# A change to a kernel

A Trainium2 kernel in raw Bass. Each change is traced through the code before it is run; then its result is given, and at the end why.

## The inputs

From the reference program:

~~~python
kernel_name = 'mk_decoder_postln_d2_seqx_r8_3d9e60'
~~~

The reference program's inputs, by name, type and shape:

~~~text
x: float32 [4, 256, 256]
ctx_2048: float32 [4, 256, 256]
L0_attn_Wq: float32 [256, 2048]
L0_attn_Wk: float32 [256, 2048]
L0_attn_Wv: float32 [256, 2048]
L0_attn_Wo: float32 [2048, 256]
L0_xattn_decay: float32 [1, 16, 1]
L0_ffn_norm_w: float32 [256]
L0_ffn_gate_w: float32 [32, 256]
L0_ffn_w13: float32 [32, 256, 256]
L0_ffn_w2: float32 [32, 128, 256]
L0_ffn_shared_gate_w: float32 [256, 128]
L0_ffn_shared_up_w: float32 [256, 128]
L0_ffn_shared_down_w: float32 [128, 256]
L1_attn_w_q: float32 [256, 2048]
L1_attn_w_kv: float32 [256, 1024]
L1_attn_w_dense: float32 [2048, 256]
L1_xattn_Wi: float32 [768, 16]
L1_xattn_bi: float32 [16]
L1_xattn_Wf: float32 [768, 16]
L1_xattn_bf: float32 [16]
L1_xattn_ln_scale: float32 [256]
L1_ffn_gate_weight: float32 [64, 256]
L1_ffn_inv_mapping: int32 [8, 8]
L1_ffn_mask_up_W: float32 [8, 256, 8]
L1_ffn_gate_W: float32 [8, 176, 256]
L1_ffn_gate_qa: float32 [8, 8, 8, 256]
L1_ffn_gate_qb: float32 [8, 8, 176, 8]
L1_ffn_gate_scale: float32 [8, 176]
L1_ffn_up_W: float32 [8, 176, 256]
L1_ffn_up_qa: float32 [8, 8, 8, 256]
L1_ffn_up_qb: float32 [8, 8, 176, 8]
L1_ffn_up_scale: float32 [8, 176]
L1_ffn_down_W: float32 [8, 256, 176]
L1_ffn_down_qa: float32 [8, 8, 8, 176]
L1_ffn_down_qb: float32 [8, 8, 256, 8]
L1_ffn_down_scale: float32 [8, 256]
L1_ffn_sh_gate_W: float32 [352, 256]
L1_ffn_sh_up_W: float32 [352, 256]
L1_ffn_sh_down_W: float32 [256, 352]
~~~

## The kernel

This version passes the check below. Parts that the changes do not touch are left out, as marked.

~~~python
from contextlib import ExitStack
import concourse.bass as bass
from concourse import mybir
import numpy as np
P = 128
B, S, D = 4, 256, 256
T = B * S
NT = T // P
DC = D // P
QT = S // P
HALF = T // 2
H, HD = 16, 128
CAUSAL = P + S
LN_EPS = 1e-5
# ... lines 15 to 22 left out
AX = mybir.AxisListType.X
# ... lines 24 to 27 left out
class Shared:
    pass
class Memory:
# ... lines 31 to 33 left out
    def sb(self, name, shape, dt=F32):
        return self.stack.enter_context(self.nc.sbuf_tensor(name, shape, dt))
    def at(self, name, shape, address, dt=F32):
        return self.nc.alloc_sbuf_tensor_at(name, shape, dt, offset=address)
    def ps(self, name, shape, dt=F32):
        return self.stack.enter_context(self.nc.psum_tensor(name, shape, dt))
    def sem(self, name):
        if not self.sems:
            self.stack.callback(self.clear)
        self.sems.append(self.nc.alloc_semaphore(name=name))
        return self.sems[-1]
# ... lines 45 to 50 left out
        for sem in self.sems:
            self.nc.release_semaphore(sem)
def product(pe, out, left, right, start=True, stop=True):
    pe.matmul(out, left[0], right[1], start=start, stop=False)
    pe.matmul(out, left[0], right[0], start=False, stop=False)
    return pe.matmul(out, left[1], right[0], start=False, stop=stop)
def keep_clock(pe, out, square, wide, times):
    for _ in range(times):
        pe.matmul(out, square, wide, start=True, stop=True)
class Parts:
    def __init__(self, m, name, shape):
        self.h, self.l = m.sb(f"{name}_h", shape, F32R), m.sb(f"{name}_l", shape, F32R)
    def __getitem__(self, at):
        return self.h[at], self.l[at]
class NormState:
# ... lines 66 to 84 left out
    def squares(self, act, tile):
        act.wait_ge(self.centred, tile + 1)
        at_least(act, self.squared, tile - 1)
        act.activation(self.sq[:, tile % 2, :], self.t[:, tile, :], ACT.Square, bias=self.nmean[:, tile:tile + 1],
                       accum_out=self.ssq[:, tile:tile + 1]).then_inc(self.squared, 1)
    def power(self, pool, tile, eps=LN_EPS):
        pool.wait_ge(self.squared, tile + 1)
        pool.tensor_scalar(self.var[:, tile:tile + 1], self.ssq[:, tile:tile + 1], 1.0 / D, eps,
                           ALU.mult, ALU.add).then_inc(self.var_done, 1)
        pool.wait_ge(self.var_done, tile + 1)
        pool.tensor_tensor(self.rstd[:, tile:tile + 1], self.var[:, tile:tile + 1], self.k.minus_half[:, 0:1],
                           ALU.pow).then_inc(self.rstd_done, 1)
    def apply(self, dve, tile):
        dve.wait_ge(self.rstd_done, tile + 1)
        dve.tensor_scalar(self.k.x[:, tile, :], self.t[:, tile, :], self.nmean[:, tile:tile + 1],
                          self.rstd[:, tile:tile + 1], ALU.add, ALU.mult).then_inc(self.normed, 1)
class WideNormState(NormState):
# ... lines 102 to 117 left out
    def mean(self, dve, tile, eps=LN_EPS):
        one = slice(tile, tile + 1)
# ... lines 120 to 127 left out
        dve.tensor_scalar(self.scaled[:, one], self.amax[:, one], self.LEAST, None, ALU.max).then_inc(self.peaked_, 1)
# ... lines 129 to 131 left out
        dve.reciprocal(self.inv[:, one], self.scaled[:, one]).then_inc(self.inverted, 1)
# ... lines 133 to 138 left out
    def squares(self, act, tile):
        act.wait_ge(self.inverted, tile + 1)
        at_least(act, self.squared, tile - 1)
        act.activation(self.sq[:, tile % 2, :], self.t[:, tile, :], ACT.Square, scale=self.inv[:, tile:tile + 1],
                       accum_out=self.ssq[:, tile:tile + 1]).then_inc(self.squared, 1)
    def power(self, pool, tile):
        one = slice(tile, tile + 1)
        pool.wait_ge(self.prepared, tile + 1)
        pool.wait_ge(self.squared, tile + 1)
        pool.tensor_scalar(self.var[:, one], self.ssq[:, one], 1.0 / D, self.eps_part[:, one], ALU.mult, ALU.add
                           ).then_inc(self.var_done, 1)
        pool.wait_ge(self.var_done, tile + 1)
        pool.tensor_tensor(self.rstd[:, one], self.var[:, one], self.k.minus_half[:, 0:1], ALU.pow
                           ).then_inc(self.rstd_done, 1)
    def gate(self, dve, tile):
        one = slice(tile, tile + 1)
# ... lines 155 to 159 left out
        dve.tensor_tensor(self.factor[:, one], self.ok[:, one], self.inv[:, one], ALU.mult).then_inc(self.gated, 1)
    def apply(self, dve, tile):
        dve.wait_ge(self.gated, tile + 1)
        dve.wait_ge(self.rstd_done, tile + 1)
        dve.tensor_scalar(self.k.x[:, tile, :], self.t[:, tile, :], self.factor[:, tile:tile + 1],
                          self.rstd[:, tile:tile + 1], ALU.mult, ALU.mult).then_inc(self.normed, 1)
class Attend:
    PROBS = 4
    TURN, MIX, KEEP = 2, 3, 4
    def __init__(self, m, k, tag, spare):
        self.k = k
        spare = spare[:, 0:6, :].rearrange("p t d -> p (t d)")
# ... lines 172 to 205 left out
    def mix(self, pe, n, b, v):
        r = b % 2
        pe.wait_ge(self.turned_kept, n + 1)
        at_least(pe, self.mixed_kept, n - 1)
        pe.matmul(self.mix_ps[:, r, 0:S], v(0), self.probsT[:, r, 0:S], start=True, stop=False, skip_group_check=True)
        pe.matmul(self.mix_ps[:, r, P:S], v(1), self.probsT[:, r, S:CAUSAL], start=False, stop=True,
                  skip_group_check=True).then_inc(self.mixed, 1)
# ... lines 213 to 240 left out
    def keep_mixed_act(self, act, n, b, head):
        act.wait_ge(self.mixed, n + 1)
        act.activation(self.mixed_out(b, head), self.mix_ps[:, b % 2, 0:S], ACT.Copy).then_inc(self.mixed_kept, 1)
    def keep_mixed(self, dve, n, r, b, head):
        dve.wait_ge(self.mixed, n + 1)
        dve.tensor_copy(self.mixed_out(b, head), self.mix_ps[:, r, 0:S]).then_inc(self.mixed_kept, 1)
class MaskedAttend(Attend):
# ... lines 248 to 250 left out
    def scale(self, act, n, b):
# ... lines 252 to 264 left out
    def maxima(self, dve, n, b):
# ... lines 266 to 268 left out
        for i, cells in enumerate((slice(0, P), slice(P, P + S))):
            done = dve.tensor_tensor_reduce(self.probs[:, b, cells], self.score_ps[:, r, cells], self.k.mask_bf[:, cells],
                                            -1.0, 3e38, ALU.add, ALU.min, self.nmax[:, b, i:i + 1])
        done.then_inc(self.maxed, 1)
    def exps(self, act, n, b):
# ... lines 274 to 276 left out
        act.activation(self.probs[:, b, P:P + S], self.probs[:, b, P:P + S], ACT.Exp, bias=self.nmax[:, b, 1:2],
                       scale=-1.0, accum_out=self.total[:, b, 1:2]).then_inc(self.exped, 1)
def layer0_attention(nc, k, I):
    with ExitStack() as stack:
# ... lines 281 to 283 left out
        w_p = Parts(m, "a0_w", [P, 2, 2, DC, HD])
# ... lines 285 to 291 left out
        at = MaskedAttend(m, k, "a0", k.y)
        squared = m.sem("a0_squared")
        x_high, x_low = m.sem("a0_x_high"), m.sem("a0_x_low")
        w_high, w_low = m.sem("a0_w_high"), m.sem("a0_w_low")
# ... lines 296 to 312 left out
        with nc.Block() as block:
# ... lines 314 to 342 left out
            def _(pe):
                def project(h, pair, par, c):
                    what, half = CHUNKS[c]
                    if what == "v":
                        pe.wait_ge(w_in[par], 48 * (pair + 1))
                    else:
                        if h == 1:
                            pe.wait_ge(w1_low, PIECE[what] + 1)
                        else:
                            pe.wait_ge(w_low, 2 * max(h - 1, 0) + PIECE[what] + 1)
                    if h == 0:
                        pe.wait_ge(x_low, DC * (half + 1))
# ... lines 355 to 372 left out
                def mix(h, par, b):
                    if b % 2 == 0:
                        pe.wait_ge(v_kept, 2 * h + b // 2 + 1)
                    at.mix(pe, 4 * h + b, b, lambda j: v[:, par, 2 * b + j, :])
# ... lines 377 to 403 left out
            def _(dve):
# ... lines 405 to 418 left out
                for half in range(2):
                    tokens = slice(half * HALF, (half + 1) * HALF)
                    for kc in range(DC):
                        dve.wait_ge(x_high, DC * half + kc + 1)
                        dve.tensor_tensor(x_l[:, kc, tokens], k.xT[:, kc, tokens], x_h[:, kc, tokens], ALU.subtract
                                          ).then_inc(x_low, 1)
# ... lines 425 to 428 left out
                for piece in range(2):
                    dve.wait_ge(w_high, 2 + piece + 1)
# ... lines 431 to 460 left out
            def _(pool):
# ... lines 462 to 473 left out
                def cut_low(h, par):
                    for piece in range(2):
                        pool.wait_ge(w_high, 2 * h + piece + 1)
                        pool.tensor_tensor(w_p.l[:, par, piece], w[:, par, piece], w_p.h[:, par, piece], ALU.subtract
                                           ).then_inc(w_low, 1)
# ... lines 479 to 490 left out
            def _(act):
# ... lines 492 to 496 left out
                def cut_high(h, pair, par):
                    act.wait_ge(w_in[par], 48 * (pair + 1))
                    at_least(act, v_proj, 2 * (h - 1))
                    for piece in range(2):
                        act.activation(w_p.h[:, par, piece], w[:, par, piece], ACT.Copy).then_inc(w_high, 1)
                load_turns(act, k, I)
                for half in range(2):
                    tokens = slice(half * HALF, (half + 1) * HALF)
                    act.wait_ge(k.x_in[half], 16 * DC)
                    for kc in range(DC):
                        act.activation(x_h[:, kc, tokens], k.xT[:, kc, tokens], ACT.Copy).then_inc(x_high, 1)
# ... lines 508 to 531 left out
E0, TOP0, CAP, I0 = 32, 4, 2 * T * 4 // 32, 128
SLOTS = E0 * CAP
ZERO_DMAS = 4
def layer0_tail(nc, k, I):
    PAIRS = NT // 2
    with ExitStack() as stack:
# ... lines 538 to 566 left out
        step = m.sem("r_step")
# ... lines 568 to 581 left out
        with nc.Block() as block:
            @block.tensor
            def _(pe):
# ... lines 585 to 593 left out
                def turn_h(t):
                    pe.wait_ge(h_done, t + 1)
                    if t < 2:
                        pe.wait_ge(r_kept, PAIRS)
# ... lines 598 to 816 left out
def layer0_experts(nc, k, I):
    RING = 4
    with ExitStack() as stack:
# ... lines 820 to 834 left out
        w_high, w_low = m.sem("e_w_high"), m.sem("e_w_low")
# ... lines 836 to 843 left out
        with nc.Block() as block:
            @block.sync
            def _(sp):
# ... lines 847 to 870 left out
                sp.wait_ge(k.scattered, NT * TOP0 * 16)
# ... lines 872 to 884 left out
            def _(pool):
                def cut_low(e, r):
                    pool.wait_ge(w_high, e + 1)
                    pool.tensor_tensor(w13_p.l[:, r], w13[:, r], w13_p.h[:, r], ALU.subtract).then_inc(w_low, 1)
# ... lines 889 to 900 left out
            def _(pe):
# ... lines 902 to 909 left out
                def up(e, r, rnd):
                    pe.wait_ge(w_low, e + 1)
# ... lines 912 to 939 left out
            def _(act):
# ... lines 941 to 944 left out
                def cut_high(e, r, rnd):
                    act.wait_ge(w_in[r], 16 * (rnd + 1))
                    at_least(act, up_done, e - RING + 1)
                    act.activation(w13_p.h[:, r], w13[:, r], ACT.Copy).then_inc(w_high, 1)
# ... lines 949 to 987 left out
def norm_tail(block, k, ln, turn_ps, turned, extra_pe=None, pe_after=None, act_after=None, act_first=None):
# ... lines 989 to 991 left out
    def _(act):
        if act_first:
            act_first(act)
        for t in range(NT + LAG + 1):
            if t < NT:
                ln.squares(act, t)
            u = t - LAG - 1
            if u >= 0:
                act.wait_ge(turned, u + 1)
                act.activation(k.xT[:, :, u * P:(u + 1) * P],
                               turn_ps[:, u % 2, 0:D].rearrange("p (c s) -> p c s", c=DC), ACT.Copy
                               ).then_inc(k.xT_ready, 1)
# ... lines 1004 to 1008 left out
    def _(pe):
        if extra_pe:
            extra_pe(pe)
        for t in range(NT):
            pe.wait_ge(ln.normed, t + 1)
            if t >= 2:
                pe.wait_ge(k.xT_ready, base + t - 1)
# ... lines 1016 to 1018 left out
            if pe_after and t:
                pe.wait_ge(k.xT_ready, base + t)
                pe_after(pe, t - 1)
        if pe_after:
            pe.wait_ge(k.xT_ready, base + NT)
            pe_after(pe, NT - 1)
GROUPS = 4
HPG = H // GROUPS
KV = GROUPS * HD
def layer1_prefetch(act, k, I):
    act.dma_start(k.w_kv[:, :, :], I["L1_attn_w_kv"].rearrange("(c p) e -> p c e", p=P)).then_inc(k.kv_in, 16)
def layer1_loads(sp, k, I):
    sp.dma_start(k.wo1[:, :, :], I["L1_attn_w_dense"].rearrange("(h p) d -> p h d", p=P)).then_inc(k.wo1_in, 16)
    for c in range(DC):
        sp.dma_start(k.cT[:, c, :], I["ctxT"][c * P:(c + 1) * P, :]).then_inc(k.ctx1_in, 16)
    for dst, name in k.loads1:
# ... lines 1035 to 1047 stand in the diff
        fetched = k.fetched
        part = m.sem("a1_part")
        w_in = [m.sem("a1_w_in0"), m.sem("a1_w_in1")]
        w_high, w_low = m.sem("a1_w_high"), m.sem("a1_w_low")
        x_low = m.sem("a1_x_low")
# ... lines 1053 to 1098 stand in the diff
                             ).then_inc(k.ctx1_in, 16)
            @block.gpsimd
            def _(pool):
                def gather(t):
# ... lines 1103 to 1138 stand in the diff
                def job(kind, which):
                    i = number[kind, which]
                    out = job_ps[:, i % 2, :]
                    at_least(pe, job_kept, i - 1)
                    if kind == "x":
                        pe.wait_ge(ln.normed, which + 1)
                        for c in range(DC):
                            last = pe.transpose(out[:, c * P:(c + 1) * P], k.x[:, which, c * P:(c + 1) * P],
                                                k.ident[:, :])
                    elif kind == "v":
                        pe.wait_ge(k.xT_ready, xT_base + which + 1)
                        if which == 0:
                            pe.wait_ge(k.kv_in, 16)
# ... lines 1152 to 1196 stand in the diff
                        at.turn(pe, u - at.TURN, (u - at.TURN) % 4)
                    if u >= at.MIX:
                        mix(u - at.MIX)
                at.turn(pe, UNITS - 2, (UNITS - 2) % 4)
                mix(UNITS - 3)
                at.turn(pe, UNITS - 1, (UNITS - 1) % 4)
                mix(UNITS - 2)
                mix(UNITS - 1)
            @block.vector
# ... lines 1206 to 1224 stand in the diff
                    dve.tensor_tensor(x_p.l[:, :, cells], k.xT[:, :, cells], x_p.h[:, :, cells], ALU.subtract
                                      ).then_inc(x_low, 1)
                cut_low(0)
                cut_low(1)
                add(0)
                ln.apply(dve, 0)
                add(1)
# ... lines 1232 to 1249 stand in the diff
                    if u in ADD:
                        add(ADD[u])
                    if u in APPLY:
                        ln.apply(dve, APPLY[u])
                    if u in LOW:
                        low(LOW[u])
                at.divide(dve, UNITS - 1, (UNITS - 1) % 4)
                for u in range(UNITS - at.KEEP, UNITS):
                    step, head, b = of(u)
                    at.keep_mixed(dve, u, u % 2, b, head)
            @block.scalar
            def _(act):
                def keep(kind, which):
                    i = number[kind, which]
                    from_ = job_ps[:, i % 2, :]
                    act.wait_ge(job_done, i + 1)
                    if kind == "x":
                        cells = slice(which * P, (which + 1) * P)
                        both = from_[:, 0:D].rearrange("p (c s) -> p c s", c=DC)
# ... lines 1269 to 1284 stand in the diff
                                              scale=HD ** -0.5)
# ... lines 1286 to 1296 stand in the diff
                ln.squares(act, 0)
# ... lines 1298 to 1317 stand in the diff
                        ln.squares(act, SQUARE[u])
                at.keep_turned(act, UNITS - 2, (UNITS - 2) % 4)
                at.keep_turned(act, UNITS - 1, (UNITS - 1) % 4)
def layer1_project(nc, k, I):
    WO_CUTS, CUTS = 4, 2
    HEADS_W, HEADS_C = H // WO_CUTS, H // CUTS
    CUT_ORDER = (("w", 0), ("c", 0), ("w", 1), ("w", 2), ("c", 1), ("w", 3))
    with ExitStack() as stack:
        m = Memory(nc, stack)
        y_ps = m.ps("p1_y_ps", [P, 2, 512])
        turn_ps = m.ps("p1_turn_ps", [P, 2, 512])
        ln = NormState(m, k, "ln_d")
        wo_h = m.at("p1_wo_h", [P, H, D], k.kT1_at, F32R)
        wo_l = m.at("p1_wo_l", [P, H, D], k.kT1_at + 4 * H * D, F32R)
        first_h = m.at("p1_first_h", [P, H, P], k.y_at, F32R)
        rounded = m.at("p1_rounded", [P, H, T], k.ctxT_at, F32R)
# ... lines 1334 to 1336 left out
        high, low = m.sem("p1_high"), m.sem("p1_low")
# ... lines 1338 to 1340 left out
        def tokens(t):
            return slice(t * P, (t + 1) * P)
        def heads_w(i):
            return slice(i * HEADS_W, (i + 1) * HEADS_W)
        def heads_c(i):
            return slice(i * HEADS_C, (i + 1) * HEADS_C)
# ... lines 1347 to 1350 left out
        with nc.Block() as block:
            @block.tensor
            def _(pe):
                def turn(t):
                    pe.wait_ge(ln.normed, t + 1)
                    if t >= 2:
                        pe.wait_ge(k.xT_ready, base + t - 1)
# ... lines 1358 to 1366 left out
                for t in range(1, NT):
                    at_least(pe, ln.summed, t - 1)
                    for h in range(H):
                        if h % HEADS_C == 0:
                            pe.wait_ge(low, CUTS * (t - 1) + h // HEADS_C + 1)
# ... lines 1372 to 1379 left out
            def _(dve):
                def cut_low(t, i):
                    dve.wait_ge(high, CUTS * (t - 1) + i + 1)
                    dve.tensor_tensor(low_of(t, heads_c(i)), k.ctxT[:, heads_c(i), tokens(t)], high_of(t, heads_c(i)),
                                      ALU.subtract).then_inc(low, 1)
                for what, i in CUT_ORDER:
# ... lines 1386 to 1389 left out
                    dve.tensor_tensor(wo_l[:, heads_w(i), :], k.wo[:, heads_w(i), :], wo_h[:, heads_w(i), :],
                                      ALU.subtract).then_inc(wo_low, 1)
                for t in range(NT):
# ... lines 1393 to 1401 left out
                    if t in (2, 4):
                        dve.wait_ge(c_high, t // 2)
                        dve.tensor_tensor(k.c_p.l[:, t // 2 - 1, :], k.cT[:, t // 2 - 1, :], k.c_p.h[:, t // 2 - 1, :],
                                          ALU.subtract).then_inc(c_low, 1)
# ... lines 1406 to 1410 left out
            def _(act):
                def cut_high(t, i):
                    if t >= 2:
                        act.wait_ge(projected, t - 1)
                    act.activation(high_of(t, heads_c(i)), k.ctxT[:, heads_c(i), tokens(t)], ACT.Copy).then_inc(high, 1)
                def keep_turned(t):
                    act.wait_ge(turned, t + 1)
                    act.activation(k.xT[:, :, tokens(t)], turn_ps[:, t % 2, 0:D].rearrange("p (c s) -> p c s", c=DC),
                                   ACT.Copy).then_inc(k.xT_ready, 1)
# ... lines 1420 to 1425 left out
                for t in range(NT):
# ... lines 1427 to 1435 left out
                    if t in (0, 2):
                        act.wait_ge(k.ctx1_in, k.ctx1_loads)
                        act.activation(k.c_p.h[:, t // 2, :], k.cT[:, t // 2, :], ACT.Copy).then_inc(c_high, 1)
# ... lines 1439 to 1441 left out
LH, LW = 16, 16
# ... lines 1443 to 1450 left out
    of_x, c, half = n // (2 * STACKS), n // 2 % STACKS, n % 2
    return (k.x_stack if of_x else k.key_stack)[:, c, half * HALF:(half + 1) * HALF]
def layer1_gates(nc, k, I):
    with ExitStack() as stack:
# ... lines 1455 to 1462 left out
        x_p = Parts(m, "g_x", [P, DC, T])
# ... lines 1464 to 1466 left out
        x_high, x_low = m.sem("g_x_high"), m.sem("g_x_low")
        stacked, kept_a, kept_v = m.sem("g_stacked"), m.sem("g_kept_a"), m.sem("g_kept_v")
        gates = m.sem("g_gates")
        step = m.sem("g_step")
# ... lines 1471 to 1482 left out
        with nc.Block() as block:
            @block.tensor
            def _(pe):
                pe.wait_ge(k.ctx1_in, k.ctx1_loads)
                pe.wait_ge(k.xT_ready, k.xT_count)
# ... lines 1488 to 1497 left out
                for n in range(4 * STACKS):
# ... lines 1499 to 1501 left out
                    if n == 2 * STACKS:
                        pe.wait_ge(x_low, DC)
# ... lines 1504 to 1509 left out
                for n, (rows, done) in enumerate(((g, g_done), (least, least_done))):
                    pe.wait_ge(done, 1)
# ... lines 1512 to 1516 left out
            def _(act):
                act.wait_ge(k.spread_in, 16)
                act.wait_ge(k.xT_ready, k.xT_count)
                for c in range(DC):
                    act.activation(x_p.h[:, c, :], k.xT[:, c, :], ACT.Copy).then_inc(x_high, 1)
# ... lines 1522 to 1525 left out
                act.activation(e[:, :], mag[:, :], ACT.Exp, scale=-1.0).then_inc(e_done, 1)
# ... lines 1527 to 1535 left out
            def _(dve):
# ... lines 1537 to 1545 left out
                for c in range(DC):
                    dve.wait_ge(x_high, c + 1)
                    dve.tensor_tensor(x_p.l[:, c, :], k.xT[:, c, :], x_p.h[:, c, :], ALU.subtract).then_inc(x_low, 1)
# ... lines 1549 to 1592 left out
class HeadNorm:
    STEPS = 12
# ... lines 1595 to 1605 left out
        self.step = m.sem("hn_step")
# ... lines 1607 to 1613 left out
    def power(self, pool, b):
        pool.wait_ge(self.var_done, b + 1)
        pool.tensor_tensor(self.rstd[:, b % 2, :], self.var[:, b % 2, :], self.k.minus_half[:, 0:1].to_broadcast([P, NQ]), ALU.pow
                           ).then_inc(self.rstd_done, 1)
    def do(self, dve, b, i):
# ... lines 1619 to 1622 left out
        if i == 0:
            dve.wait_ge(self.raw_kept, GROUPS_B * (b + 1))
            done = dve.scalar_tensor_tensor(self.rnorm[:, :, :], self.raw[:, :, :, LW], -1.0, self.raw[:, :, :, LW],
                                            ALU.mult, ALU.max)
        elif i == 1:
            done = dve.tensor_tensor(self.norm[:, :, :], self.rnorm[:, :, :], k.least[:, :, heads], ALU.max)
        elif i == 2:
            done = dve.tensor_scalar(self.normed[:, :, :], self.norm[:, :, :], 1e-6, None, ALU.add)
        elif i == 3:
            done = dve.reciprocal(self.rnorm[:, :, :], self.normed[:, :, :])
        elif i == 4:
# ... lines 1634 to 1637 left out
            done = dve.tensor_reduce(self.by_head(self.hsum), self.hv, AX, ALU.add)
        elif i == 5:
            done = dve.tensor_scalar(self.nmu[:, :], self.hsum[:, :], -1.0 / LW, None, ALU.mult)
        elif i == 6:
            done = dve.tensor_tensor(hc, self.hv, self.wide(self.nmu), ALU.add)
        elif i == 7:
            done = dve.tensor_tensor(self.sq, hc, hc, ALU.mult)
        elif i == 8:
            done = dve.tensor_reduce(self.by_head(self.ssq), self.sq, AX, ALU.add)
# ... lines 1647 to 1650 left out
        elif i == 10:
            dve.wait_ge(self.rstd_done, b + 1)
            done = dve.tensor_tensor(self.hs, hc, self.wide(rstd), ALU.mult)
        else:
            done = dve.tensor_tensor(k.h[:, QT * b:QT * (b + 1), :],
# ... lines 1656 to 1658 left out
        done.then_inc(self.step, 1)
    def residual(self, dve, t):
        k, ln = self.k, self.k.ln_e
# ... lines 1662 to 1665 left out
class TokenTurn:
    def __init__(self, k, m, tag, banks, first):
        self.k, self.banks, self.first = k, banks, first
        self.base = k.xT_count - first
        self.turned = m.sem(f"{tag}_turned")
    def turn(self, pe, t):
# ... lines 1672 to 1674 left out
        if t - self.first >= len(self.banks):
            pe.wait_ge(k.xT_ready, self.base + t + 1 - len(self.banks))
# ... lines 1677 to 1679 left out
    def keep(self, act, t):
        k = self.k
        act.wait_ge(self.turned, t - self.first + 1)
        bank = self.banks[(t - self.first) % len(self.banks)]
        act.activation(k.xT[:, :, t * P:(t + 1) * P], bank[:, 0:D].rearrange("p (c s) -> p c s", c=DC), ACT.Copy
                       ).then_inc(k.xT_ready, 1)
EARLY = NT // 2
def layer1_lstm(nc, k, I):
# ... lines 1688 to 1690 left out
    with ExitStack() as stack:
        m = Memory(nc, stack)
        hn, ln = k.hn, k.ln_e
# ... lines 1694 to 1716 left out
        with nc.Block() as block:
# ... lines 1718 to 1729 left out
            def _(pe):
# ... lines 1731 to 1755 left out
                def mix(G):
                    b, g = divmod(G, GROUPS_B)
                    pe.wait_ge(C_done, GROUP * (G + 1))
                    at_least(pe, hT_kept, G)
                    if g == 0:
                        pe.wait_ge(v_ready, b + 1)
                    for q, j in ((0, 0), (1, 0), (1, 1)):
                        for i in range(GROUP):
                            h = GROUP * g + i
                            cells = C[:, h % (2 * GROUP), (q + j) * P:(q + j + 1) * P]
                            last = pe.matmul(hT_ps[i * VW:(i + 1) * VW, q * P:(q + 1) * P], v_b[:, j, h, :], cells,
                                             start=j == 0, stop=j == q, tile_position=(0, i * VW))
                    last.then_inc(mixed, 1)
# ... lines 1769 to 1777 left out
                for n in range(LH * B):
# ... lines 1779 to 1781 left out
                    G = n // GROUP - 1
# ... lines 1783 to 1795 left out
            def _(act):
# ... lines 1797 to 1808 left out
                for n in range(LH * B):
# ... lines 1810 to 1818 left out
                    G = n // GROUP - 2
# ... lines 1820 to 1877 left out
def layer1_route(nc, k, I):
    with ExitStack() as stack:
        m = Memory(nc, stack)
        hn, ln = k.hn, k.ln_e
# ... lines 1882 to 1927 left out
        step = m.sem("s_step")
# ... lines 1929 to 1937 left out
        with nc.Block() as block:
# ... lines 1939 to 1944 left out
            def _(pe):
                x_base = k.xT_count - NT
                def logits(half, ts):
                    pe.wait_ge(k.xT_ready, x_base + ts[-1] + 1)
# ... lines 1949 to 1963 left out
                def turn_dense(half):
                    pe.wait_ge(dense_done, half + 1)
                    if half == 0:
                        pe.wait_ge(k.xT_ready, x_base + EARLY + 2)
# ... lines 1968 to 1980 left out
                def turn_soft(half):
                    pe.wait_ge(soft_again, half + 1)
                    pe.wait_ge(cleared, 2)
                    if half == 0:
                        pe.wait_ge(k.xT_ready, x_base + NT)
# ... lines 1986 to 2227 left out
class ExpertWeights:
    def __init__(self, m, k, I):
        self.I = I
# ... lines 2231 to 2254 left out
        r, I, w_in = e % 2, self.I, self.w_in[e % 2]
# ... lines 2256 to 2269 left out
    def scale(self, pool, e):
# ... lines 2271 to 2301 left out
    def cut_mu_low(self, pool, e):
# ... lines 2303 to 2305 left out
        pool.tensor_tensor(rest, self.mu_w[2 * SIDE:3 * SIDE, e % 2, :], rest, ALU.subtract).then_inc(self.mu_low, 1)
        pool.wait_ge(self.mu_low, e + 1)
    def cut_up_low(self, pool, e):
        r = e % 2
        pool.wait_ge(self.up_high, e + 1)
        pool.tensor_tensor(self.up.l[:, r], self.up_w[:, r], self.up.h[:, r], ALU.subtract).then_inc(self.up_low, 1)
# ... lines 2312 to 2316 left out
    def cut_dqa_low(self, pool, e):
        r = e % 2
        pool.wait_ge(self.dqa_high, e + 1)
        pool.tensor_tensor(self.dqa.l[:, r], self.dqa_w[:, r], self.dqa.h[:, r], ALU.subtract).then_inc(self.dqa_low, 1)
# ... lines 2321 to 2328 left out
def layer1_experts(nc, k, I, O):
    with ExitStack() as stack:
# ... lines 2331 to 2362 left out
        ln = NormState(m, k, "ln_f", t=k.y)
        ln.summed = added
        y_out = O["y"].rearrange("b (t p) d -> p (b t) d", p=P)
        N = 2 * F1
        def power_of_two(pool, t):
            pair = slice(t, t + 2)
# ... lines 2369 to 2374 left out
        with nc.Block() as block:
# ... lines 2376 to 2396 left out
            def _(pe):
# ... lines 2398 to 2423 left out
                def gate_up_lora(n):
# ... lines 2425 to 2434 left out
                    product(pe, gu_ps[:, 2, :], lora[:, e, 2 * P:3 * P], aw_p[:, :], False, True).then_inc(gu_done, 1)
# ... lines 2436 to 2537 left out
            def _(dve):
# ... lines 2539 to 2552 left out
                def weigh_rest(n):
                    dve.wait_ge(aw_high, n + 1)
                    dve.tensor_tensor(aw_p.l[:, :], aw[:, :], aw_p.h[:, :], ALU.subtract).then_inc(aw_low, 1)
                def add(n, q):
                    t = n % 2 * 4 + q
                    dve.wait_ge(down_done, 2 * n + q // 2 + 1)
                    at_least(dve, added, 4 * (n - 2) + q + 1)
                    dve.scalar_tensor_tensor(k.y[:, t, :], down_ps[:, q // 2, q % 2 * D:(q % 2 + 1) * D], k.scalar[:, t, n // 2:n // 2 + 1],
                                             k.y[:, t, :], ALU.mult, ALU.add).then_inc(added, 1)
# ... lines 2562 to 2575 left out
                for n in range(N):
# ... lines 2577 to 2607 left out
                    dve.tensor_tensor(act1_p.l[KR:P, n % 2, :], act1[KR:P, :], act1_p.h[KR:P, n % 2, :],
                                      ALU.subtract).then_inc(awd_low, 1)
# ... lines 2610 to 2684 left out
    after = np.where(np.arange(P)[:, None] > np.arange(P)[None, :], -1e30, 0.0)
# ... lines 2686 to 2723 left out
def load_x(sp, k, I, half):
    tokens = slice(half * HALF, (half + 1) * HALF)
    for c in range(DC):
        sp.dma_start(k.xT[:, c, tokens], I["xT"][c * P:(c + 1) * P, tokens]).then_inc(k.x_in[half], 16)
# ... lines 2728 to 2747 left out
def build(nc, I, O):
    with ExitStack() as stack:
        m = Memory(nc, stack)
        k = Shared()
        k.x = m.sb("x", [P, NT, D])
        k.xT = m.sb("xT", [P, DC, T])
# ... lines 2754 to 2765 left out
        k.weight = m.sb("weight", [P, NT, TOP0])
        k.to_slot = m.sb("to_slot", [P, NT, TOP0], I32)
        k.from_slot = m.sb("from_slot", [P, NT, TOP0], I32)
        k.slots = nc.dram_tensor("slots", [SLOTS, D], F32, kind="Internal").ap()
        k.out_slots = nc.dram_tensor("out_slots", [SLOTS, D], F32, kind="Internal").ap()
        k.minus_half = m.sb("minus_half", [P, 1])
        k.x_tok_loaded, k.ctx_loaded, k.consts, k.wo0_in = (
            m.sem(n) for n in ("x_tok_loaded", "ctx_loaded", "consts", "wo0_in"))
        k.x_in = [m.sem("x_in0"), m.sem("x_in1")]
        k.turns_in, k.masks_in = m.sem("turns_in"), m.sem("masks_in")
        k.xT_ready, k.hT_ready = m.sem("xT_ready"), m.sem("hT_ready")
        k.zeros_ready = m.sem("zeros_ready")
        k.zeroed, k.scattered = m.sem("zeroed"), m.sem("scattered")
        k.stored = [m.sem(f"e_stored{r}") for r in range(4)]
        k.xT_count = 0
# ... lines 2781 to 2787 stand in the diff
        k.y_at = -(-nc.sbuf_base // 32) * 32
        k.y = m.sb("y_moe", [P, NT, D])
        with ExitStack() as inner:
            mi = Memory(nc, inner)
            k.ctxT = mi.sb("attnT", [P, H, T])
            k.wo = mi.sb("wo", [P, H, D])
            k.cos_q, k.cos_k, k.sin_q, k.sin_k = (mi.sb(n, [P, S]) for n in ("cos_q", "cos_k", "sin_q", "sin_k"))
            k.zeros = mi.sb("zeros", [P, 1024])
            layer0_attention(nc, k, I)
            layer0_tail(nc, k, I)
        k.wo1 = m.sb("wo1", [P, H, D])
        k.w_kv, k.c_tok, k.wo = k.hT, k.h, k.wo1
        layer0_experts(nc, k, I)
        k.least = m.sb("least", [P, QT, P])
        k.hn = HeadNorm(m, k)
        k.ln_e = NormState(m, k, "ln_e", k.h, k.cT[:, 1, 0:2 * D].rearrange("p (a d) -> p a d", a=2))
        k.c_stack = stack.enter_context(ExitStack())
        mc = Memory(nc, k.c_stack)
        k.c_p = Parts(mc, "c_p", [P, DC, T])
        k.spread_w, k.spread = k.hT[:, :, :].rearrange("p c t -> p (c t)"), mc.sb("spread", [P, 2, 2, 4, P], F32R)
        k.kv_stack = stack.enter_context(ExitStack())
        mk = Memory(nc, k.kv_stack)
        k.kT1_at = -(-nc.sbuf_base // 32) * 32
        k.kT1 = mk.sb("kT1", [P, GROUPS, T])
        k.v1 = mk.sb("v1", [P, NT, KV])
        layer1(nc, k, I, O)
def constants():
    freqs = (1.0 / 10000.0 ** (np.arange(0, HD, 2, dtype=np.float32) / HD)).astype(np.float32)
    ang = np.outer(np.arange(S, dtype=np.float32), freqs)
    cos, sin = (np.repeat(f(ang).astype(np.float32).T, 2, 0) for f in (np.cos, np.sin))
    sin[0::2] *= -1.0
    scale = np.float32(1.0 / np.sqrt(HD))
    late = np.where(np.arange(P)[None, :] > np.arange(P)[:, None], -1e30, 0.0)
    mask = np.concatenate([late, 0 * late, late], 1)
    return {"ident": np.eye(P, dtype=np.float32), "ident_bf": np.eye(P).astype(mybir.dt.np(BF16)),
            "mask_bf": mask.astype(mybir.dt.np(BF16)), "cos_q": cos * scale, "cos_k": cos, "sin_q": sin * scale,
# ... lines 2824 to 2826 left out
def layouts(a):
    c = np.ascontiguousarray
    return {"xT": c(a["x"].reshape(T, D).T), "ctxT": c(a["ctx_2048"].reshape(T, D).T),
            "decay": c(np.repeat(a["L0_xattn_decay"].reshape(H), D // H).reshape(DC, P).T),
            "norm_w": np.tile(a["L0_ffn_norm_w"], (P, 1)), "gate_wT": c(a["L0_ffn_gate_w"].T),
            "shared_up": np.concatenate([a["L0_ffn_shared_gate_w"], a["L0_ffn_shared_up_w"]], 1)}
USED = ("L0_attn_Wk", "L0_attn_Wo", "L0_attn_Wq", "L0_attn_Wv", "L0_ffn_shared_down_w", "L0_ffn_w13", "L0_ffn_w2",
        "L1_attn_w_dense", "L1_attn_w_kv", "L1_attn_w_q", "L1_ffn_down_scale", "after_bf", "b_f", "b_i",
# ... lines 2835 to 2837 left out
        "shared_up", "sin_k", "sin_q", "spread", "up1", "up_scale1", "w_f", "w_i", "x", "xT")
def kernel(**inputs):
# ... lines 2840 to 2847 left out
    arrays, I = {}, {}
    for name in sorted(USED):
        v = a[name]
        arrays[f"in_{name}_dram"] = np.ascontiguousarray(v)
        I[name] = nc.dram_tensor(f"in_{name}_dram", v.shape, mybir.dt.from_np(v.dtype), kind="ExternalInput").ap()
    O = {"y": nc.dram_tensor("out_0_dram", (B, S, D), F32, kind="ExternalOutput").ap()}
# ... lines 2854 to 2858 left out
~~~

## The check

Each version is built for the chip and then run in the instruction-level simulator with its race detector on. The run must end, and the outputs must be finite and agree with the reference within bounds. A version can fail by a data race, a semaphore race, a deadlock, NaN or inf, wrong values, a read of memory that it has not written, or a refusal by the build. The simulator fills memory that was never written with NaN and refuses most reads of bytes that still belong to an earlier tile.

## Change 1, to the kernel above

~~~diff
--- before.py
+++ after.py
@@ -1035,13 +1035,20 @@
         sp.dma_start(dst, I[name]).then_inc(k.ctx1_in, 16)
 def layer1_attention(nc, k, I):
     UNITS = B * H
-    STEPS = 2 * H
+    PAIRS = H // 2
+    STEPS = B * PAIRS
+    BATCH = H
     with ExitStack() as stack:
         m = Memory(nc, stack)
-        kT, v = k.kT1, k.v1
-        w = m.sb("a1_w", [P, 2, DC, HD])
-        w_p, x_p = Parts(m, "a1_w", [P, 2, DC, HD]), k.c_p
-        q = k.y[:, 0:4, :]
+        KEPT, W_BYTES = 2, 4 * 2 * DC * 2 * HD
+        kT = m.at("a1_kT", [P, GROUPS, KEPT * S], k.kT1_at)
+        v = m.at("a1_v", [P, KEPT * QT, KV], k.kT1_at + 4 * GROUPS * KEPT * S)
+        spare = k.kT1_at + 4 * GROUPS * KEPT * S + 4 * KEPT * QT * KV
+        w = m.at("a1_w", [P, 2, DC, 2 * HD], spare)
+        w_h = m.at("a1_w_h", [P, 2, DC, 2 * HD], spare + W_BYTES, F32R)
+        w_l = m.at("a1_w_l", [P, 2, DC, 2 * HD], spare + 2 * W_BYTES, F32R)
+        q = m.at("a1_q", [P, 4, S], spare + 3 * W_BYTES)
+        x_p = k.c_p
         ln = NormState(m, k, "ln_c", k.x)
         job_ps = m.ps("a1_job_ps", [P, 2, 512])
         at = MaskedAttend(m, k, "a1", k.h)
@@ -1053,46 +1060,48 @@
         job_done, job_kept = m.sem("a1_job_done"), m.sem("a1_job_kept")
         xT_base = k.xT_count
         k.xT_count += NT
-        EARLY = 4
-        first = [("x", 0), ("v", 0), ("x", 1), ("v", 1), ("kb", (0, 0)), ("qb", (0, 0)), ("qb", (1, 0)),
-                 ("x", 2)]
-        later = [("x", 4), ("v", 4), ("x", 5), ("v", 5), ("x", 6), ("v", 6), ("x", 7), ("v", 7),
-                 ("k", 4), ("k", 5), ("k", 6), ("k", 7)]
+        first = [("x", 0), ("v", 0), ("x", 1), ("v", 1), ("k", (0, 0)), ("q", 0), ("k", (1, 0))]
         beside = [[] for _ in range(UNITS)]
-        beside[0] = [("v", 2), ("kb", (1, 0))]
-        beside[1] = [("x", 3), ("kb", (2, 0)), ("kb", (3, 0)), ("kb", (0, 1)), ("qb", (0, 1)), ("qb", (1, 1)), ("v", 3)]
-        beside[3] = [("kb", (1, 1))]
-        beside[5] = [("kb", (2, 1)), ("kb", (3, 1))]
-        for u in range(2, UNITS):
-            if u % 2 == 0 and u // 2 + 1 < STEPS:
+        for u in range(0, UNITS, 2):
+            if u // 2 + 1 < STEPS:
                 beside[u].append(("q", u // 2 + 1))
-            elif u >= 7 and (u - 7) // 2 < len(later):
-                beside[u].append(later[(u - 7) // 2])
+        beside[1].append(("k", (2, 0)))
+        beside[3].append(("k", (3, 0)))
+        ADD, SQUARE, APPLY, LOW = {}, {}, {}, {}
+        for b in range(1, B):
+            u = BATCH * (b - 1)
+            for i in range(QT):
+                t = QT * b + i
+                ADD[u + 2 + 4 * i], SQUARE[u + 3 + 4 * i], APPLY[u + 5 + 4 * i], LOW[u + 8 + 4 * i] = t, t, t, t
+                beside[u + 7 + 4 * i].append(("x", t))
+                beside[u + 9 + 4 * i].append(("v", t))
+            beside[u + 15] += [("k", (0, b)), ("k", (1, b))]
+            beside[u + 17].append(("k", (2, b)))
+            beside[u + 19].append(("k", (3, b)))
         number = {job: i for i, job in enumerate(first + [job for jobs in beside for job in jobs])}
-        ADD, SQUARE, APPLY, LOW = ({first_u + 4 * t: 4 + t for t in range(4)} for first_u in (2, 3, 5, 8))
         def got(t, j):
             row = TOP0 * t + j
             return k.ctxT[:, row // 2, HALF + row % 2 * D:HALF + (row % 2 + 1) * D]
         def of(u):
-            if u < EARLY:
-                return u % 2, u % 2, u // 2
-            return u // 2, u // 2 % H, u // (2 * H) * 2 + u % 2
-        def q_job(u):
-            step, head, b = of(u)
-            return number["qb", (head, b)] if u < EARLY else number["q", step]
+            step = u // 2
+            return step, 2 * (step % PAIRS) + u % 2, step // PAIRS
+        def keys(b, i, j):
+            return slice(b % KEPT * S + i, b % KEPT * S + j)
+        def value(t):
+            return t % (KEPT * QT)
         with nc.Block() as block:
             @block.sync
             def _(sp):
                 for step in range(STEPS):
                     at_least(sp, w_low, step - 1)
-                    head = step % H
-                    sp.dma_start(w[:, step % 2], I["L1_attn_w_q"][:, head * HD:(head + 1) * HD
+                    pair = step % PAIRS
+                    sp.dma_start(w[:, step % 2], I["L1_attn_w_q"][:, pair * 2 * HD:(pair + 1) * 2 * HD
                                                                   ].rearrange("(c p) d -> p c d", p=P)
                                  ).then_inc(w_in[step % 2], 16)
                     if step == 6:
                         layer1_loads(sp, k, I)
-                    if step == 20:
-                        sp.wait_ge(job_kept, number["k", 7] + 1)
+                    if step == 28:
+                        sp.wait_ge(job_kept, number["k", (3, B - 1)] + 1)
                         sp.dma_start(k.spread_w, I["spread"]).then_inc(k.spread_in, 16)
                 sp.wait_ge(at.turned, UNITS)
                 sp.dma_start(k.c_tok[:, :, :], I["ctx_2048"].rearrange("b (t p) d -> p (b t) d", p=P)
@@ -1103,36 +1112,35 @@
                     for j in range(TOP0):
                         pool.indirect_dma_start(got(t, j), None, k.out_slots[:, :],
                                                 bass.IndirectOffsetOnAxis(k.from_slot[:, t, j:j + 1], 0)
-                                                ).then_inc(fetched[t], 16)
+                                                ).then_inc(fetched[t][j], 16)
                 def cut_low(step):
                     pool.wait_ge(w_high, step + 1)
-                    pool.tensor_tensor(w_p.l[:, step % 2], w[:, step % 2], w_p.h[:, step % 2], ALU.subtract
+                    pool.tensor_tensor(w_l[:, step % 2], w[:, step % 2], w_h[:, step % 2], ALU.subtract
                                        ).then_inc(w_low, 1)
                 gather(0)
                 gather(1)
                 ln.power(pool, 0)
+                ln.power(pool, 1)
                 gather(2)
-                ln.power(pool, 1)
-                gather(3)
-                ln.power(pool, 2)
-                ln.power(pool, 3)
-                gather(4)
-                cut_low(2)
-                gather(5)
-                cut_low(3)
-                ln.power(pool, 4)
-                gather(6)
-                cut_low(4)
-                cut_low(5)
-                gather(7)
-                ln.power(pool, 5)
-                cut_low(6)
-                cut_low(7)
-                ln.power(pool, 6)
-                cut_low(8)
-                cut_low(9)
-                ln.power(pool, 7)
-                for step in range(10, STEPS):
+                for b in range(1, B):
+                    step, t = PAIRS * (b - 1), QT * b
+                    if b == 1:
+                        cut_low(2)
+                    else:
+                        cut_low(step + 1)
+                        cut_low(step + 2)
+                    ln.power(pool, t)
+                    gather(t + 1)
+                    cut_low(step + 3)
+                    cut_low(step + 4)
+                    ln.power(pool, t + 1)
+                    cut_low(step + 5)
+                    if b + 1 < B:
+                        gather(t + 2)
+                    cut_low(step + 6)
+                    cut_low(step + 7)
+                    cut_low(step + 8)
+                for step in range(STEPS - PAIRS + 1, STEPS):
                     cut_low(step)
             @block.tensor
             def _(pe):
@@ -1152,45 +1160,35 @@
                         for c in range(DC):
                             last = pe.matmul(out, k.xT[:, c, which * P:(which + 1) * P], k.w_kv[:, c, KV:2 * KV],
                                              start=c == 0, stop=c == DC - 1)
-                    elif kind == "kb":
+                    elif kind == "k":
                         g, b = which
-                        pe.wait_ge(k.xT_ready, xT_base + 2 * b + 2)
+                        pe.wait_ge(k.xT_ready, xT_base + QT * b + QT)
                         for c in range(DC):
                             last = pe.matmul(out[:, 0:S], k.w_kv[:, c, g * HD:(g + 1) * HD],
                                              k.xT[:, c, b * S:(b + 1) * S], start=c == 0, stop=c == DC - 1)
-                    elif kind == "qb":
-                        step, b = which
-                        pe.wait_ge(w_low, step + 1)
-                        pe.wait_ge(x_low, 2 * b + 2)
-                        for c in range(DC):
-                            last = product(pe, out[:, 0:S], w_p[:, step, c, :], x_p[:, c, b * S:(b + 1) * S],
-                                           c == 0, c == DC - 1)
-                    elif kind == "k":
-                        half, g = divmod(which, GROUPS)
-                        pe.wait_ge(k.xT_ready, xT_base + 4 * half + 4)
-                        for c in range(DC):
-                            last = pe.matmul(out, k.w_kv[:, c, g * HD:(g + 1) * HD],
-                                             k.xT[:, c, half * HALF:(half + 1) * HALF], start=c == 0, stop=c == DC - 1)
                     else:
-                        half = which // H
+                        b = which // PAIRS
                         pe.wait_ge(w_low, which + 1)
-                        pe.wait_ge(x_low, 4 * half + 4)
-                        for c in range(DC):
-                            last = product(pe, out, w_p[:, which % 2, c, :], x_p[:, c, half * HALF:(half + 1) * HALF],
-                                           c == 0, c == DC - 1)
+                        pe.wait_ge(x_low, QT * b + QT)
+                        for a in range(2):
+                            for c in range(DC):
+                                last = product(pe, out[:, a * S:(a + 1) * S], weights(which, c, a),
+                                               x_p[:, c, b * S:(b + 1) * S], c == 0, c == DC - 1)
                     last.then_inc(job_done, 1)
+                def weights(step, c, a):
+                    return (w_h[:, step % 2, c, a * HD:(a + 1) * HD], w_l[:, step % 2, c, a * HD:(a + 1) * HD])
                 def mix(u):
                     step, head, b = of(u)
                     g = head // HPG
-                    at.mix(pe, u, u % 4, lambda j: v[:, 2 * b + j, g * HD:(g + 1) * HD])
+                    at.mix(pe, u, u % 4, lambda j: v[:, value(QT * b + j), g * HD:(g + 1) * HD])
                 for one in first:
                     job(*one)
                 for u in range(UNITS):
                     step, head, b = of(u)
-                    if u < EARLY or u % 2 == 0:
-                        pe.wait_ge(job_kept, q_job(u) + 1)
+                    if u % 2 == 0:
+                        pe.wait_ge(job_kept, max(number["q", step], number["k", (head // HPG, b)]) + 1)
                     at.scores(pe, u, u % 4, lambda i, j: q[:, u % 4, i:j],
-                              lambda i, j: kT[:, head // HPG, b * S + i:b * S + j])
+                              lambda i, j: kT[:, head // HPG, keys(b, i, j)])
                     for one in beside[u]:
                         job(*one)
                     if u >= at.TURN:
@@ -1206,19 +1204,20 @@
             def _(dve):
                 parts = [0]
                 def add(t):
-                    dve.wait_ge(fetched[t], TOP0 * 16)
                     for j in range(TOP0 - 1):
+                        dve.wait_ge(fetched[t][j], 16)
                         dve.scalar_tensor_tensor(k.y[:, t, :], got(t, j), k.weight[:, t, j:j + 1], k.y[:, t, :],
                                                  ALU.mult, ALU.add).then_inc(part, 1)
                         parts[0] += 1
                         dve.wait_ge(part, parts[0])
+                    dve.wait_ge(fetched[t][TOP0 - 1], 16)
                     dve.scalar_tensor_tensor(ln.t[:, t, :], got(t, TOP0 - 1), k.weight[:, t, TOP0 - 1:TOP0],
                                              k.y[:, t, :], ALU.mult, ALU.add, accum_out=ln.sum[:, t:t + 1]
                                              ).then_inc(ln.summed, 1)
                     ln.mean(dve, t)
                 def cut_low(step):
                     dve.wait_ge(w_high, step + 1)
-                    dve.tensor_tensor(w_p.l[:, step], w[:, step], w_p.h[:, step], ALU.subtract).then_inc(w_low, 1)
+                    dve.tensor_tensor(w_l[:, step], w[:, step], w_h[:, step], ALU.subtract).then_inc(w_low, 1)
                 def low(t):
                     cells = slice(t * P, (t + 1) * P)
                     dve.wait_ge(job_kept, number["x", t] + 1)
@@ -1232,18 +1231,10 @@
                 low(0)
                 ln.apply(dve, 1)
                 low(1)
-                add(2)
-                ln.apply(dve, 2)
-                add(3)
                 for u in range(UNITS):
                     at.maxima(dve, u, u % 4)
-                    if u == 1:
-                        ln.apply(dve, 3)
                     if u:
                         at.divide(dve, u - 1, (u - 1) % 4)
-                    if u == 1:
-                        low(2)
-                        low(3)
                     if u >= at.KEEP:
                         step, head, b = of(u - at.KEEP)
                         at.keep_mixed(dve, u - at.KEEP, u % 2, b, head)
@@ -1269,16 +1260,10 @@
                         act.activation(k.xT[:, :, cells], both, ACT.Copy).then_inc(k.xT_ready, 1)
                         done = act.activation(x_p.h[:, :, cells], both, ACT.Copy)
                     elif kind == "v":
-                        done = act.activation(v[:, which, :], from_, ACT.Copy)
-                    elif kind == "kb":
+                        done = act.activation(v[:, value(which), :], from_, ACT.Copy)
+                    elif kind == "k":
                         g, b = which
-                        done = act.activation(kT[:, g, b * S:(b + 1) * S], from_[:, 0:S], ACT.Copy)
-                    elif kind == "qb":
-                        step, b = which
-                        done = act.activation(q[:, 2 * b + step, :], from_[:, 0:S], ACT.Copy, scale=HD ** -0.5)
-                    elif kind == "k":
-                        half, g = divmod(which, GROUPS)
-                        done = act.activation(kT[:, g, half * HALF:(half + 1) * HALF], from_, ACT.Copy)
+                        done = act.activation(kT[:, g, keys(b, 0, S)], from_[:, 0:S], ACT.Copy)
                     else:
                         r = 2 * (which % 2)
                         done = act.activation(q[:, r:r + 2, :].rearrange("p t d -> p (t d)"), from_, ACT.Copy,
@@ -1286,11 +1271,9 @@
                     done.then_inc(job_kept, 1)
                 def cut_high(step):
                     act.wait_ge(w_in[step % 2], 16 * (step // 2 + 1))
-                    if step in (2, 3):
-                        act.wait_ge(job_done, number["qb", (step - 2, 1)] + 1)
-                    elif step >= 4:
+                    if step >= 2:
                         act.wait_ge(job_done, number["q", step - 2] + 1)
-                    act.activation(w_p.h[:, step % 2], w[:, step % 2], ACT.Copy).then_inc(w_high, 1)
+                    act.activation(w_h[:, step % 2], w[:, step % 2], ACT.Copy).then_inc(w_high, 1)
                 act.activation(at.total[:, 3, 0:1], k.ident[:, 0:1], ACT.Exp)
                 cut_high(0)
                 cut_high(1)
@@ -1298,20 +1281,15 @@
                 keep("x", 0)
                 ln.squares(act, 1)
                 keep("v", 0)
-                keep("x", 1)
-                keep("v", 1)
-                ln.squares(act, 2)
-                for one in first[-4:]:
+                for one in first[2:]:
                     keep(*one)
-                ln.squares(act, 3)
+                cut_high(2)
                 for u in range(UNITS):
                     at.exps(act, u, u % 4)
                     if 2 <= u and u % 2 == 0 and u // 2 + 2 < STEPS:
                         cut_high(u // 2 + 2)
                     for one in beside[u]:
                         keep(*one)
-                        if one == ("qb", (1, 1)):
-                            cut_high(2)
                     if u >= at.TURN:
                         at.keep_turned(act, u - at.TURN, (u - at.TURN) % 4)
                     if u in SQUARE:
@@ -2781,7 +2759,7 @@
         k.spread_in = m.sem("spread_in")
         k.y_stored = m.sem("y_stored")
         k.sh1_in = m.sem("sh1_in")
-        k.fetched = [m.sem(f"c_fetched{t}") for t in range(NT)]
+        k.fetched = [[m.sem(f"c_fetched{t}_{j}") for j in range(TOP0)] for t in range(NT)]
         layer1_memory(m, k)
         k.h = m.sb("h", [P, NT, D])
         k.hT = m.sb("hT", [P, DC, T])
~~~

### Trace

1. Inventory, in diff order.
- Setup hunk: PAIRS=8, STEPS=32, BATCH=16. `kT`, `v`, `w`, `w_h`, `w_l` and `q` are placed with `m.at` from `k.kT1_at`. `x_p` stays `k.c_p`, and `q` leaves `k.y`.
- Job tables: `first`, `beside`, ADD/SQUARE/APPLY/LOW, `of`, `keys` (b%2) and `value` (t%4).
- SP: loads pairs of heads; the spread load moves to step 28.
- Pool: one semaphore per gather; new order of gather, power and cut.
- PE: "k" is per batch; "q" is two heads in one bank; `weights`, `mix` and the unit wait change.
- DVE: waits per `fetched[t][j]`; the preamble for tiles 2 and 3 goes.
- ACT: new keep targets, `cut_high` waits and preamble.
- Build: `k.fetched` becomes 8x4 semaphores.

2. Do the placed buffers fit? kT = 4·4·512 = 8192 bytes. v = 4·4·512 = 8192, so spare starts at 16384. W_BYTES = 4·2·2·256 = 4096, so three copies reach 28672. q = 4·4·256 = 4096 reaches 32768. The reserved `kT1` (4·4·1024 = 16384) plus `v1` (4·8·512 = 16384) is 32768. The fit is exact, with no overlap between the six. Later, `wo_h`/`wo_l` of layer1_project take the same bytes in another Block.

3. Are units, heads and q slots consistent? `of(0)`=(0,0,0), `of(1)`=(0,1,0), `of(17)`=(8,1,1), `of(63)`=(31,15,3). SP loads columns pair·256 onward, and `weights(step,c,a)` takes half a, which is head 2·pair+a. ACT puts the bank into slots r, r+1 with r=2·(step%2). Unit u reads u%4 = 2·(step%2)+u%2, which matches.

4. Two q groups share one bank: a=0 runs start..stop, then a=1 starts. The Trainium skill (PSUM) says a start clears written bits over the bank, not data. Group a=0 has had its last product by then, so nothing is overwritten. 512 fp32 is one bank. ACT reads after `last.then_inc(job_done, 1)`, and matmuls complete in order.

5. Job numbers: x0=0, v0=1, x1=2, v1=3, k(0,0)=4, q0=5, k(1,0)=6. Then q1 at u=0, k(2,0) at 1, q2 at 2, k(3,0) at 3. Tile 2: x at 7, v at 9; tile 3: x at 11, v at 13. Batch 1 keys sit at 15, 15, 17, 19. The last batch: x6 39, v6 41, x7 43, v7 45, keys 47, 47, 49, 51. The highest of these indices is 51 < 64. ACT keeps `first[2:]` after x0 and v0, then each `beside[u]`, the same order as PE.

6. Can scores read keys too early? Even units wait for max(q, k). Unit 0 waits 6; unit 4 needs k(1,0), count 7. Units 8 and 12 need keys from u=1 and 3. Unit 16 needs k(0,1) from u=15; 20, 24 and 28 need keys from 15, 17 and 19. An odd unit has the same step and same group (HPG=4), so the even wait covers it.

7. Ring reuse of keys: k(g,2) overwrites slot 0 from u=31, while batch 0 scores end at unit 15. k(g,3) overwrites slot 1 from u=47, after unit 31. ACT writes after `job_done`, which follows those matmuls on PE.

8. Ring reuse of values: v4 takes slot 0 at u=25; the last batch 0 mix, unit 15, is issued at u=18. v6 takes slot 2 at 41; unit 31 is mixed at 34. For reading, mix(16) at u=19 follows the unit 16 wait, which covers v2 and v3. mix(48) at u=51 follows the unit 48 wait, which covers v6 and v7.

9. q reuse: q1 goes to slots 2,3 before unit 2. q(s+1), issued after scores(2s), replaces the slots of units 2s-2 and 2s-1. Its `job_done` covers their reads.

10. Weight ring: SP step 2 waits w_low≥1. `cut_high(2)` waits w_in[0]≥32 and job_done≥6, and q0 itself waits x_low≥2. `low(1)` on DVE follows both DVE cuts, so Pool's `cut_low(2)` increments only after both DVE increments. No mixed-origin count arises. The ACT loop cuts 3 at u=2 up to 31 at u=58, each waiting for q of step-2. `w_l` is rewritten only after w_high, hence after that same q job.

11. Does Pool cut each step once? b=1: 2, 3, 4, 5, 6, 7, 8. b=2: 9, 10, 11, 12, 13, 14, 15, 16. b=3: 17 to 24. Tail: 25 to 31. Gathers: 0, 1, 2, then 3, 4, 5, 6, 7. Powers: 0 to 7 in order.

12. Does power(2) in front of cut_low(3) close a cycle? PE needs cut 3 for q3, after scores(4). power(2) needs squares(2), at the end of ACT u=3. That needs add(2) at DVE u=2 and PE work through u=3 (scores, k(3,0), turn(1)), none of which uses w_low≥4. power(3) in front of cut 5: q5 is at PE u=8, while squares(3) ends ACT u=7 and needs x2, whose apply is at DVE u=5. Middle: power(4) precedes cut 11; q11 is at PE u=20 and squares(4) at ACT u=19. Cut 10 before it needs cut_high(10) at ACT u=16 and q8 from PE u=14. Last: power(7) precedes cut 21; q21 is at PE u=40 and squares(7) at ACT u=39. Every trip leaves one unit of room.

13. Does the tile chain reach q in time? x3 at 11, low(3) at DVE u=12, q8 at u=14 waits x_low≥4. low(5) is at 28 and q16 at 30 waits 6. low(7) is at 44 and q24 at 46 waits 8. DVE's low(t) waits for a keep of the preceding unit.

14. Start: power(1) now precedes gather(2). squares(1) follows keep x0, which needs apply(0) and power(0). add(1) needs only gather(1), issued earlier. x1 needs apply(1). No wait there names gather(2), so it closes.

15. Late gathers against mixed outputs in `ctxT`: `mixed_out` is left out; the landing place is taken as head, columns b·256. Tile 6 rows are 24..27, heads 12,13; tile 7 is heads 14,15, columns from 512. Batch 2 output of head 0 is kept at u=36, head 12 at 48. add(7) is at u=38, after waiting all four fetches. Tiles 4 and 5 are added at 18 and 22. Batches 0 and 1 use columns below 512.

16. y: add(t) reads `k.y[:, t]` as late as u=38. q would have destroyed tiles 2,3 there, but now sits at `spare + 3 * W_BYTES`.

17. SP at step 28 waits for k(3,3), kept at u=51, before overwriting `hT`, which holds w_kv; v7 came at 45. Step 29 is first needed by cut_high(29) at ACT u=54, so no cycle. `layer1_loads` keeps its w_low≥5 gate; the destinations in `loads1` are left out.

18. `fetched[t][j]` gets exactly 16 and is waited at 16, and the four DMAs no longer share a count. Semaphores grow by 24; the total cannot be formed. No other printed line uses `k.fetched`.

19. Weighing: no fault was found. Remaining doubts are the semaphore total and unseen load destinations. The riskiest new access is the late gather for tile 7 inside `ctxT`, closed by `dve.wait_ge(fetched[t][TOP0 - 1], 16)` ten units before head 14 is written. Next is power ahead of cuts, which has one unit of room. The forecast is a pass.

Verdict before the run: it passes the check (chance of passing: 87 in 100).

### Result

The version passed the check. It also gave the right result on a Trainium2 chip.

## Why change 1 passed

A near version failed with a data race:

~~~text
RaceCondition: Single-core race (core 0)
WRITE(y_moe) without proper synchronization with prior op READ(y_moe) which is PE instruction #2008, but this WRITE is only synchronized with PE instructions through #1990.
Prior Instruction I-6045 :  PE Matmult wait:S[a1_maxed]>=6 out=[dt.float32@a1_score_ps_set+512:[[1024, 128], [1, 128]]] in=[dt.float32@kT1_set+1024:[[4096, 128], [1, 128]], dt.float32@y_moe_set+768:[[2048, 128], [1, 128]]] start_tensor_calc=True stop_tensor_calc=True tile_size=(128, 128) tile_position=(0, 0) 
[cut]
~~~

From that version to this one (the hunks that bear on the fault; 5 others are left out):

~~~diff
--- before.py
+++ after.py
@@ -1041,11 +1041,13 @@
     with ExitStack() as stack:
         m = Memory(nc, stack)
-        kT, v = k.kT1, k.v1[:, 0:NT // 2, :]
-        spare = k.v1_at + 4 * KV * (NT // 2)
+        KEPT, W_BYTES = 2, 4 * 2 * DC * 2 * HD
+        kT = m.at("a1_kT", [P, GROUPS, KEPT * S], k.kT1_at)
+        v = m.at("a1_v", [P, KEPT * QT, KV], k.kT1_at + 4 * GROUPS * KEPT * S)
+        spare = k.kT1_at + 4 * GROUPS * KEPT * S + 4 * KEPT * QT * KV
         w = m.at("a1_w", [P, 2, DC, 2 * HD], spare)
-        w_p = Shared()
-        w_p.h, w_p.l = m.at("a1_w_h", [P, 2, DC, 2 * HD], spare + 4 * KV * 2, F32R), m.sb("a1_w_l", [P, 2, DC, 2 * HD], F32R)
+        w_h = m.at("a1_w_h", [P, 2, DC, 2 * HD], spare + W_BYTES, F32R)
+        w_l = m.at("a1_w_l", [P, 2, DC, 2 * HD], spare + 2 * W_BYTES, F32R)
+        q = m.at("a1_q", [P, 4, S], spare + 3 * W_BYTES)
         x_p = k.c_p
-        q = k.y[:, 0:4, :]
         ln = NormState(m, k, "ln_c", k.x)
         job_ps = m.ps("a1_job_ps", [P, 2, 512])
@@ -1084,6 +1086,8 @@
             step = u // 2
             return step, 2 * (step % PAIRS) + u % 2, step // PAIRS
+        def keys(b, i, j):
+            return slice(b % KEPT * S + i, b % KEPT * S + j)
         def value(t):
-            return t % (NT // 2)
+            return t % (KEPT * QT)
         with nc.Block() as block:
             @block.sync
@@ -1185,5 +1189,5 @@
                         pe.wait_ge(job_kept, max(number["q", step], number["k", (head // HPG, b)]) + 1)
                     at.scores(pe, u, u % 4, lambda i, j: q[:, u % 4, i:j],
-                              lambda i, j: kT[:, head // HPG, b * S + i:b * S + j])
+                              lambda i, j: kT[:, head // HPG, keys(b, i, j)])
                     for one in beside[u]:
                         job(*one)
@@ -1260,5 +1264,5 @@
                     elif kind == "k":
                         g, b = which
-                        done = act.activation(kT[:, g, b * S:(b + 1) * S], from_[:, 0:S], ACT.Copy)
+                        done = act.activation(kT[:, g, keys(b, 0, S)], from_[:, 0:S], ACT.Copy)
                     else:
                         r = 2 * (which % 2)
~~~

The place most easily broken is the home of `q`. Tile 3 is now added inside the unit loop: `ADD[u + 2 + 4 * i]` gives `add(3)` at u=6, which reads and writes `k.y[:, 3, :]`. In the near version `q = k.y[:, 0:4, :]`, so slot 3 of `q` is those same bytes.

The message shows this. `y_moe_set+768` is slot 3 (3·256), and `kT1_set+1024` is group 1, which fits scores of unit 7 (head 7). It does not name the writer. Likely it is DVE's `add(3)`: at u=6 DVE has waited only for the scores of unit 6, while PE may still be reading slot 3 for unit 7. By the code, `q` would also have overwritten the residual in tiles 2 and 3 before their adds (not run separately).

The line that prevents it is `q = m.at("a1_q", [P, 4, S], spare + 3 * W_BYTES)`. Its room comes from the ring of two batches of keys, addressed by `keys`: 8192 + 8192 + 3·4096 + 4096 = 32768 bytes, exactly the reserved `kT1` and `v1`. The old kernel kept `q` in `k.y` safely because `add(2)` and `add(3)` stood before the unit loop, and later adds touched only tiles 4 to 7. The deciding rule, from code and message: a write needs an order after every earlier read of its bytes.

The trace in hindsight. The forecast was right. Step 16 decided it: it names `q` in `k.y` destroying tiles 2 and 3 and closes that with the new placement; steps 2, 7 and 9 support it with the byte sum and the reuse of keys and slots. Step 19 is false in "ten units before head 14 is written": `add(7)` is at u=38, and head 14 of batch 2 is unit 46, kept at u=50, so twelve. Step 15 rested on a guess about `mixed_out`, and step 17 left the `loads1` destinations open. The pass settles for the simulator that the semaphores fit and that no race arises there; the chip run gave the right result.

To carry over. When work is moved from a preamble into a pipelined loop, check each buffer it reads or writes for a second tenant that was safe only because that work had finished before the loop.
